# A change to a kernel

A Trainium2 kernel in raw Bass. Each change is traced through the code before it is run; then its result is given, and at the end why.

## The inputs

From the reference program:

~~~python
kernel_name = 'mk_adj_ffn_d1_adj_r2_c386f8'
~~~

The reference program's inputs, by name, type and shape:

~~~text
x: float32 [64, 128, 128]
adj: int32 [64, 128, 128]
L0_gnn_weight: float32 [3, 128, 128]
L0_gnn_w_ih: float32 [384, 128]
L0_gnn_w_hh: float32 [384, 128]
L0_gnn_b_ih: float32 [384]
L0_gnn_b_hh: float32 [384]
L0_ffn_W1: float32 [128, 512]
L0_ffn_b1: float32 [512]
L0_ffn_Wg: float32 [512, 8]
L0_ffn_bg: float32 [8]
L0_ffn_Wd: float32 [8, 512, 128]
L0_ffn_bd: float32 [8, 128]
~~~

## The kernel

This version passes the check below. Parts that the changes do not touch are left out, as marked.

~~~python
import concourse.bass as bass
from concourse import mybir
from contextlib import ExitStack
fp32 = mybir.dt.float32
f32r = mybir.dt.float32r
bf16 = mybir.dt.bfloat16
i32 = mybir.dt.int32
u32 = mybir.dt.uint32
ALU = mybir.AluOpType
ACT = mybir.ActivationFunctionType
AX = mybir.AxisListType
P = 128
GR = 4
NT = GR * P
LAYERS = 3
QUAD = 4
UNITS = QUAD * LAYERS
def build(nc, x, adj, W, w_ih, w_hh, b_ih, b_hh, W1, b1, Wg, bg, Wd, bd, out):
    GRAPHS = x.shape[0]
    GROUPS = GRAPHS // GR
# ... lines 21 to 33 left out
    SGROUPS = -(-SLOTS // GR)
    FINE = SGROUPS - 3
    RING = 6
    NOBODY = 1 << 20
    EARLY = 8
    ACT_ROWS = 3
    EARLY_SG = (EARLY * GR - E + 1) // GR
    EARLY_SLOTS = EARLY_SG * GR
    LATE_SLOTS = SLOTS - EARLY_SLOTS
# ... lines 43 to 45 left out
    with ctx:
# ... lines 47 to 50 left out
        ident = sb("ident", [P, P])
        half = sb("half", [P, QUAD * GR])
        before = sb("before", [P, P], bf16)
# ... lines 54 to 74 left out
        hn_hi, hn_lo = sb("hn_hi", [P, 2, NT], f32r), sb("hn_lo", [P, 2, NT], f32r)
# ... lines 76 to 79 left out
        xn = sb("xn", [P, QUAD, NT])
# ... lines 81 to 104 left out
        esum, rsum = sb("esum", [P, 1]), sb("rsum", [P, 1])
        used = sb("used", [P, E + 1])
        room, shift = sb("room", [P, E]), sb("shift", [P, E])
        first_used = sb("first_used", [P, 1])
        tab = sb("tab", [P, 3])
        tables = sb("tables", [1, 3, P], i32)
        row_tab, wd_tab, bd_tab = (tables[:, k, :] for k in range(3))
        pad_tab = sb("pad_tab", [1, E], i32)
        padrow = sb("padrow", [P, ROW])
        adj_f = adj_i[:, :, :].rearrange("p g n -> p (g n)").bitcast(fp32)
        HT = adj_f[:, 0:2 * KC * NT].rearrange("p (b k n) -> p b k n", b=2, k=KC)
        rows = adj_f[:, 2 * KC * NT:2 * KC * NT + RING * GR * ROW].rearrange(
            "p (b s r) -> p b s r", b=RING, s=GR)
        home = sb("home", [P, SGROUPS, GR], u32)
        yb = r_sb[:, :, :].rearrange("p b (s c) -> p b s c", s=GR)
        yo = cand[:, :, :].rearrange("p b (s c) -> p b s c", s=GR)
        bank = [ctx.enter_context(nc.psum_tensor(f"bank{i}", [P, NT], fp32)) for i in range(8)]
# ... lines 122 to 127 stand in the diff
        b_in = sem("b_in")
        x_in, adj_in = [sem("x_in"), sem("x_in_odd")], [sem("adj_in"), sem("adj_in_odd")]
        passed = sem("passed")
        blank_ok = sem("blank_ok")
        c_id, c_msk, c_gp, c_dv = sem("c_id"), sem("c_msk"), sem("c_gp"), sem("c_dv")
        hh_tr, ih_tr, wl_tr, wt_sb, wf_ps = (sem(n) for n in ("hh_tr", "ih_tr", "wl_tr", "wt_sb", "wf_ps"))
        whi_done, wlo_done = sem("whi_done"), sem("wlo_done")
        w1_hi_done, w1_lo_done = sem("w1_hi_done"), sem("w1_lo_done")
        hh_ps, r_ps, z_ps, in_ps, ag_ps, t_ps, f_ps = (
            sem(n) for n in ("hh_ps", "r_ps", "z_ps", "in_ps", "ag_ps", "t_ps", "f_ps"))
        aghi_ok, r_ok, z_ok, n_ok, hnhi_ok, hthi_ok, h0_ok, h0hi_ok, x0hi_ok = (
            sem(n) for n in ("aghi_ok", "r_ok", "z_ok", "n_ok", "hnhi_ok", "hthi_ok", "h0_ok", "h0hi_ok", "x0hi_ok"))
        aglo_ok, h_ok, hnlo_ok, h0lo_ok, rhn_ok, cand_ok, x1_ok, adj_ok = (
            sem(n) for n in ("aglo_ok", "h_ok", "hnlo_ok", "h0lo_ok", "rhn_ok", "cand_ok", "x1_ok", "adj_ok"))
        bn_ok, mv_ok, var_ok, rstd_ok, xn_ok, shift_ok = (
            sem(n) for n in ("bn_ok", "mv_ok", "var_ok", "rstd_ok", "xn_ok", "shift_ok"))
        diff_ok, zd_ok, htlo_ok, x0lo_ok, x0lo_first = (
            sem(n) for n in ("diff_ok", "zd_ok", "htlo_ok", "x0lo_ok", "x0lo_first"))
        g_bn, g_mv, g_rstd, g_xn, g_t, g_xhi, g_xlo, g_w1, g_h, g_lg, g_lgT = (
            sem("g_" + n) for n in ("bn", "mv", "rstd", "xn", "t", "xhi", "xlo", "w1", "h", "lg", "lgT"))
        g_dve, g_sh, g_oh, g_th, g_rk, g_prob, g_pos, g_out, g_pdve, g_place, g_base = (
# ... lines 149 to 152 left out
        tb, t_ch, tab_ps, tab_ok, pad_ok = sem("tb"), sem("t_ch"), sem("tab_ps"), sem("tab_ok"), sem("pad_ok")
        t_made, t_ends, t_zero, t_used, t_late = (sem("t_" + n) for n in ("made", "ends", "zero", "used", "late"))
        e_in, e_xn, e_t, e_xhi, e_xlo, e_w1, e_h, e_y, e_yb, e_yo, e_out = (
            sem("e_" + n) for n in ("in", "xn", "t", "xhi", "xlo", "w1", "h", "y", "yb", "yo", "out"))
# ... lines 157 to 159 left out
        def hold(eng, s, value):
            if not isinstance(value, int) or value > 0:
                eng.wait_ge(s, value)
# ... lines 163 to 169 left out
        KINDS = {"all": (0, 1, 2), "first": (0,), "later": (1, 2), "inner": (0, 1), "last": (2,)}
        def layer(u):
            return (u % UNITS) // QUAD
        def exists(u):
            return 0 <= u < UN
        def first(u):
            return exists(u) and layer(u) == 0
        def made(kind, u):
            return sum(1 for v in range(u + 1) if layer(v) in KINDS[kind])
        def group(u):
            return (u // UNITS) * QUAD + u % QUAD
        def graph0(u):
            return group(u) * GR
        def ahead(s):
            return (3, 3, 2, 1, 3) if s < 3 else (9, 8, 5, 2, 2)
        STATS, SCALE, NORMAL, SPLIT, EDGES = range(5)
        EARLY_STATS = GROUPS - QUAD
        GATE_STATS = 3 + UNITS
# ... lines 188 to 194 stand in the diff
        def landed(n, ways):
            return (n // ways + 1) * (GR * 16)
        def inside(s, n):
            return 0 <= s < n
        def routed(s):
            return (s - 3) // 2 if s % 2 and inside(s - 3, GROUPS) else None
        def placed(s):
            return (s - 4) // 2 if s % 2 == 0 and inside(s - 4, GROUPS) else None
        FFN_LOADS = 16 * 6
        def slots(sg):
            return min(GR, SLOTS - sg * GR)
        def cols(sg):
            return slots(sg) * P
        def sent(half):
            return sum(slots(sg) for sg in range(SGROUPS) if sg % 2 == half)
        block = ctx.enter_context(nc.Block())
        @block.sync
        def _(sp):
# ... lines 213 to 244 left out
            sp.wait_ge(tab_ok, 1)
            sp.wait_ge(g_early, EARLY * GR * 16)
# ... lines 247 to 254 left out
            sp.wait_ge(tab_ok, 2)
            sp.wait_ge(g_late, (GROUPS - EARLY) * GR * 16)
# ... lines 257 to 262 left out
        def _(pool):
            nc.gpsimd.memset(ident[:], 0.0).then_inc(c_id, 1)
# ... lines 265 to 268 left out
            nc.gpsimd.affine_select(out=ident[:], in_=ident[:], compare_op=ALU.not_equal, fill=1.0, base=0,
# ... lines 270 to 278 left out
            nc.gpsimd.iota(slot_i[:], [[0, 1]], base=0, channel_multiplier=1).then_inc(c_gp, 1)
            nc.gpsimd.memset(padrow[:, 0:TOKEN], 0.0).then_inc(c_gp, 1)
            nc.gpsimd.memset(padrow[:, TOKEN:ROW], float(NOBODY)).then_inc(c_gp, 1)
            pool.wait_ge(c_gp, 8)
            nc.gpsimd.memset(used[:, E:E + 1], 0.0).then_inc(t_zero, 1)
            def first_rows_low(u):
                hold(pool, x0hi_ok, made("first", u))
                nc.gpsimd.tensor_tensor(hn_lo[:, u % 2, :], xn[:, u % QUAD, :],
                                        hn_hi[:, u % 2, :].bitcast(fp32), ALU.subtract).then_inc(x0lo_ok, 1)
            def old_state(u):
                g, b = u % QUAD, u % 2
                hold(pool, n_ok, made("all", u))
                nc.gpsimd.tensor_tensor(diff[:, b, :], hT[:, g, :], n_sb[:, b, :], ALU.subtract).then_inc(diff_ok, 1)
                hold(pool, diff_ok, made("all", u))
                nc.gpsimd.tensor_tensor(diff[:, b, :], z_sb[:, g, :], diff[:, b, :], ALU.mult).then_inc(zd_ok, 1)
            def first_step(s):
                if s == 0:
                    first_rows_low(1)
# ... lines 297 to 303 stand in the diff
                    old_state(1)
                    state_low(0)
            def state_low(u):
                hold(pool, hthi_ok, made("inner", u))
                nc.gpsimd.tensor_tensor(hT_lo[:, u % QUAD, :], hT[:, u % QUAD, :], hT_hi[:, u % QUAD, :].bitcast(fp32),
                                        ALU.subtract).then_inc(htlo_ok, 1)
            def step_gnn(s):
                if first(s + 1):
                    first_rows_low(s + 1)
                if exists(s - 1):
                    old_state(s - 1)
                u = s + ahead(s)[SCALE]
                if first(u):
                    row_scale(u)
                u = s - 2
                if exists(u) and layer(u) < LAYERS - 1:
                    state_low(u)
                if s in (2 * UNITS, 3 * UNITS, 4 * UNITS):
                    row_scales(s // UNITS - 2)
            def row_scale(u):
                var = mv[:, u % QUAD, :, 1]
                hold(pool, mv_ok, made("first", u))
# ... lines 326 to 329 left out
                hold(pool, var_ok, made("first", u))
                nc.gpsimd.tensor_tensor(var, var, half[:, 0:GR], ALU.pow).then_inc(rstd_ok, 1)
                if u >= ACT_UNITS:
                    pool.wait_ge(shift_ok, 2 * (made("first", u) - ACT_UNITS) - 1)
                    pool.wait_ge(rstd_ok, made("first", u))
# ... lines 335 to 347 left out
            def gate_step(s):
                if s == 3:
                    row_scales(QUADS - 1)
                q = placed(s)
                if q is not None:
                    if q == 0:
                        pool.wait_ge(g_tok, 1)
                    pool.wait_ge(g_prob, q + 1)
                    pool.wait_ge(g_pos, q + 1)
                    settle(pool)
                    for j in range(DUO):
                        nc.gpsimd.indirect_dma_start(
                            out=sorted_rows, out_offset=bass.IndirectOffsetOnAxis(ap=pos[:, q, j:j + 1], axis=0),
                            in_=xrow[:, q * DUO + j, :], in_offset=None).then_inc(
                                g_early if q * DUO < EARLY * GR else g_late, 16)
# ... lines 363 to 379 left out
            for s in range(3, GROUPS + 3):
                gate_step(s)
            for s in range(1, SGROUPS + 1):
                step(s)
                if s in RETIRE:
                    nc.gpsimd.drain()
        @block.tensor
        def _(pe):
# ... lines 388 to 391 left out
            def weight_turned(k, o, done):
                for j in range(3):
                    last = nc.tensor.transpose(o[:, j * P:(j + 1) * P], wraw[:, 3 * k + j, :], ident[:])
                last.then_inc(done, 1)
            def fused(l):
                nc.tensor.matmul(WF[l][:, 0:3 * P], wT[:, 3 + l, :], wT[:, 0:3, :].rearrange("p g e -> p (g e)"),
                                 start=True, stop=True).then_inc(wf_ps, 1)
            def unit_turned(u):
                if layer(u) == 0:
                    hold(pe, xn_ok, made("first", u))
                    src = xn
                else:
                    hold(pe, h_ok, made("all", u - 4))
                    src = hT
                hold(pe, h0_ok, made("first", u - 1))
                for j in range(GR):
                    last = nc.tensor.transpose(pT[:, j * P:(j + 1) * P], src[:, u % QUAD, j * P:(j + 1) * P], ident[:])
                last.then_inc(t_ps, 1)
            def neighbours(u):
# ... lines 411 to 417 stand in the diff
                for j in range(GR):
                    c = slice(j * P, (j + 1) * P)
                    nc.tensor.matmul(pAG[:, c], hn_hi[:, u % 2, c], A[:, u % QUAD, c], start=True, stop=False)
                    last = nc.tensor.matmul(pAG[:, c], hn_lo[:, u % 2, c], A[:, u % QUAD, c], start=False, stop=True)
                last.then_inc(ag_ps, 1)
            def rehearse(count):
                for _ in range(count):
                    nc.tensor.matmul(pAG[:], blank[:, 0:P], blank[:], start=True, stop=True)
            def opening():
                pe.wait_ge(blank_ok, 1)
                rehearse(11)
                pe.wait_ge(c_id, 2)
                pe.wait_ge(hh_in, 16)
                weight_turned(1, pZ, hh_tr)
                pe.wait_ge(ih_in, 16)
                weight_turned(0, pR, ih_tr)
                pe.wait_ge(wl_in, 16)
# ... lines 435 to 442 left out
            def step_gnn(s):
                g, b = s % QUAD, s % 2
                if exists(s):
                    if layer(s) == 0:
                        hold(pe, h0hi_ok, made("first", s))
                        hold(pe, h0lo_ok, made("first", s))
# ... lines 449 to 458 left out
                if exists(u) and layer(u) == LAYERS - 1:
                    hold(pe, h_ok, made("all", u))
                    hold(pe, x1_ok, made("last", u - 1))
                    for j in range(GR):
                        last = nc.tensor.transpose(pF[:, j * P:(j + 1) * P], hT[:, u % QUAD, j * P:(j + 1) * P], ident[:])
# ... lines 464 to 475 left out
                    if s == QUAD:
                        pe.wait_ge(whi_done, LAYERS + 1)
                        pe.wait_ge(wlo_done, LAYERS + 1)
                    for k, (o, done) in enumerate(((pR, r_ps), (pZ, z_ps), (pGI, in_ps))):
                        if k == 2:
                            hold(pe, cand_ok, made("all", s - 1))
                        w = slice(k * P, (k + 1) * P)
                        three(o[:], wf_hi[:, layer(s), w], wf_lo[:, layer(s), w], ag_hi[:, b, :], ag_lo[:, b, :],
                              start=(k == 2), stop=True).then_inc(done, 1)
                if s < FIRST_STEPS:
                    unit_turned(u)
                if s == 0:
                    fused(1)
                    fused(2)
                if exists(u):
                    neighbours(u)
            def turned(g):
# ... lines 493 to 500 stand in the diff
                last.then_inc(g_t, 1)
            HB = (pR, pZ, pGH, pGI)
            def hidden(xb, chunks, done, n=NT):
                for k in chunks:
                    w = slice(k * P, (k + 1) * P)
                    three(HB[k][:, 0:n], w1_hi[:, w], w1_lo[:, w], hT_hi[:, xb, 0:n], hT_lo[:, xb, 0:n],
                          start=True, stop=True).then_inc(done, 1)
# ... lines 508 to 513 stand in the diff
                if s == GROUPS:
                    rows_ready(0)
                    pe.wait_ge(g_h, GROUPS * KC - 2)
                    hidden(0, (0, 1), e_w1)
                    turned_rows(1)
                if inside(s, GROUPS):
                    if s == 0:
                        pe.wait_ge(w1_hi_done, 1)
                        pe.wait_ge(w1_lo_done, 1)
                        for read in (r_ok, z_ok, rhn_ok, cand_ok):
                            pe.wait_ge(read, UN)
                    pe.wait_ge(g_xhi, s + 1)
                    pe.wait_ge(g_xlo, s + 1)
                    hold(pe, g_h, s * KC - 2)
                    hidden(s % 2, (0, 1), g_w1)
                if inside(s - 1, GROUPS):
                    if s == 1:
                        pe.wait_ge(ffn_in, FFN_LOADS)
                    pe.wait_ge(g_h, s * KC)
                    pair, half_of = (s - 1) // 2, slice((s - 1) % 2 * P, ((s - 1) % 2 + 1) * P)
                    hold(pe, g_lgT, pair - 1)
                    for k in range(KC):
                        quarter = HT[:, (s - 1) % 2, k, :].rearrange("p (g q t) -> p q g t", g=GR, q=P // CT)
                        for q in range(P // CT):
                            last = nc.tensor.matmul(LG[pair % 2][q * CT:(q + 1) * CT, half_of], wg_sb[:, k, :], quarter[:, q, :, :],
                                                    start=(k == 0), stop=(k == KC - 1), tile_position=(0, q * CT))
                    last.then_inc(g_lg, 1)
                if inside(s, GROUPS):
                    hold(pe, g_h, s * KC)
                    hidden(s % 2, (2, 3), g_w1)
                if s == GROUPS:
                    pe.wait_ge(g_h, GROUPS * KC)
                    hidden(0, (2, 3), e_w1)
                q = routed(s)
                if q is not None:
                    if q == 0:
                        pe.wait_ge(c_msk, 3)
                        pe.wait_ge(x1_ok, GROUPS)
                    pe.wait_ge(g_oh, q + 1)
                    hold(pe, g_pos, q)
                    nc.tensor.matmul(pF[:, 0:(DUO + 1) * E], before[:], oh[:, q % 2, :, :].rearrange("p g e -> p (g e)"),
                                     start=True, stop=False)
                    for j in range(1, DUO + 1):
                        last = nc.tensor.matmul(pF[:, j * E:(DUO + 1) * E], ones[:],
                                                oh[:, q % 2, 0:DUO + 1 - j, :].rearrange("p g e -> p (g e)"),
                                                start=False, stop=(j == DUO))
# ... lines 560 to 571 stand in the diff
                pe.wait_ge(e_xhi, sg + 1)
                pe.wait_ge(e_xlo, sg + 1)
# ... lines 574 to 581 stand in the diff
            held = []
            def weights_at(sg):
                if sg == 0:
                    pe.wait_ge(tab_ok, 1)
                if sg == EARLY_SG:
                    pe.wait_ge(tab_ok, 2)
                return places(mybir.EngineType.PE, wd_tab, sg, (E - 1) * KC * P)
            def expert(sg, j, o, at):
                for k in range(KC):
                    last = nc.tensor.matmul(o, HT[:, sg % 2, k, j * P:(j + 1) * P], wd_sb[:, bass.ds(at + k * P, P)],
                                            start=(k == 0), stop=(k == KC - 1))
# ... lines 593 to 601 stand in the diff
                    hidden(s % 2, (0, 1), e_w1)
                    at = weights_at(s - 1)
                    hidden(s % 2, (2, 3), e_w1)
                    if s == SGROUPS - 2:
                        held.append(weights_at(s))
                if inside(s + 1, SGROUPS):
                    turned_rows(s + 1)
                if inside(s - 1, SGROUPS):
                    o = (pX, pAG)[(s - 1) % 2]
                    if s - 1 < 2:
                        pe.wait_ge(g_lgT, PAIRS - 1 + (s - 1))
                    pe.wait_ge(e_h, s * KC)
                    if s - 1 < FINE:
                        hold(pe, e_yb, (s - 2) * GR)
                        for j in range(GR):
                            last = expert(s - 1, j, o[:, j * P:(j + 1) * P], at[j])
                        last.then_inc(e_y, GR)
# ... lines 619 to 622 left out
                one, two = SGROUPS - 2, SGROUPS - 1
                at_one = held[0]
                rows_ready(two)
                slot_alone(one, 0, at_one)
                hidden(two % 2, (0,), e_w1, cols(two))
                at_two = weights_at(two)
                slot_alone(one, 1, at_one)
                hidden(two % 2, (1, 2), e_w1, cols(two))
                slot_alone(one, 2, at_one)
                hidden(two % 2, (3,), e_w1, cols(two))
                slot_alone(one, 3, at_one)
                pe.wait_ge(e_h, SGROUPS * KC)
                for j in range(slots(two)):
                    slot_alone(two, j, at_two)
            opening()
            for s in range(UN):
                step_gnn(s)
# ... lines 640 to 649 stand in the diff
            step(2)
            table(2)
            for s in range(3, SGROUPS - 1):
                step(s)
            last_rows()
        @block.scalar
        def _(act):
            act.dma_start(wraw[:, 0:3, :], w_ih.rearrange("(g p) e -> p g e", p=P)).then_inc(ih_in, 16)
            act.dma_start(wraw[:, 6:9, :], W.rearrange("l d e -> d l e")).then_inc(wl_in, 16)
            act.dma_start(bi[:], b_ih.rearrange("(k p) -> p k", p=P), allow_slow_non_contiguous=True).then_inc(b_in, 16)
            act.dma_start(bh[:], b_hh.rearrange("(k p) -> p k", p=P), allow_slow_non_contiguous=True).then_inc(b_in, 16)
            def fused_high(l):
                act.wait_ge(wf_ps, l + 1)
                nc.scalar.activation(wf_hi[:, l, :], WF[l][:, 0:3 * P], ACT.Copy).then_inc(whi_done, 1)
            def opening():
                act.wait_ge(blank_ok, 1)
                nc.scalar.activation(wake[:], blank[:, 0:1], ACT.Sigmoid)
# ... lines 667 to 674 left out
                nc.scalar.activation(hT_hi[:, 0, :], pT[:], ACT.Copy).then_inc(h0hi_ok, 1)
                fused_high(0)
                act.wait_ge(h0lo_ok, 1)
                nc.scalar.activation(hT[:, 0, :], pT[:], ACT.Copy).then_inc(h0_ok, 1)
# ... lines 679 to 681 left out
            def normalise(u):
                act.wait_ge(shift_ok, 2 * (made("first", u) - ACT_UNITS))
                for j in range(GR):
                    last = nc.scalar.activation(xn[:, u % QUAD, j * P:(j + 1) * P], xres[:, graph0(u) + j, :], ACT.Identity,
                                                bias=shift_by[:, u % QUAD, j:j + 1], scale=mv[:, u % QUAD, j, 1:2])
                last.then_inc(xn_ok, 1)
            def gate_rows(g, part):
                act.wait_ge(g_shift, 2 * (g // QUAD + 1))
                for j in (2 * part, 2 * part + 1):
                    at = g * GR + j
                    last = nc.scalar.activation(xn[:, g % 4, j * P:(j + 1) * P], xres[:, at, :], ACT.Identity,
# ... lines 693 to 695 left out
            def rows_high(u):
                hold(act, xn_ok, made("first", u))
                nc.scalar.activation(hn_hi[:, u % 2, :], xn[:, u % QUAD, :], ACT.Copy).then_inc(x0hi_ok, 1)
            def rows_turned_high(u):
                hold(act, t_ps, made("all", u))
                nc.scalar.activation(hT_hi[:, u % QUAD, :], pT[:], ACT.Copy).then_inc(h0hi_ok, 1)
# ... lines 702 to 707 left out
            def step_gnn(s):
                b, u = s % 2, s + 1
                if exists(s):
                    hold(act, ag_ps, made("all", s))
                    nc.scalar.activation(ag_hi[:, b, :], pAG[:], ACT.Copy).then_inc(aghi_ok, 1)
# ... lines 713 to 727 left out
                if s >= 3 and first(s + ahead(s)[NORMAL]):
# ... lines 729 to 731 left out
                if exists(u) and s >= FIRST_STEPS:
                    if layer(u) == 0:
                        rows_turned_high(u)
                    else:
                        hold(act, t_ps, made("all", u))
                        nc.scalar.activation(hn_hi[:, u % 2, :], pT[:], ACT.Copy).then_inc(hnhi_ok, 1)
# ... lines 738 to 742 left out
                if first(u):
                    act.wait_ge(h0lo_ok, made("first", u))
                    nc.scalar.activation(hT[:, u % QUAD, :], pT[:], ACT.Copy).then_inc(h0_ok, 1)
# ... lines 746 to 752 left out
                if s >= 3 and first(s + ahead(s)[SPLIT]):
# ... lines 754 to 757 left out
            def turned_high(g):
                act.wait_ge(g_t, g + 1)
                nc.scalar.activation(hT_hi[:, g % 2, :], pT[:], ACT.Copy).then_inc(g_xhi, 1)
# ... lines 761 to 765 left out
            def gate_step(s):
                if s > 0 and inside(s + 1, GROUPS):
                    turned_high(s + 1)
                if s + 1 == GROUPS:
                    expert_high(0)
                if s == GROUPS:
                    gelus(0, 0, (0, 1), e_w1, e_h)
                    expert_high(1)
                if inside(s, GROUPS):
                    hold(act, g_lg, s - 1)
                    gelus(s % 2, s, (0, 1), g_w1, g_h)
                if s == 0:
                    turned_high(1)
                    new_state(UN - 1)
                if inside(s + 3, GROUPS):
                    gate_rows(s + 3, 0)
                q = routed(s)
                if q is not None:
                    b = q % 2
                    act.wait_ge(g_sh, q + 1)
                    hold(act, g_prob, q - 1)
                    nc.scalar.activation(th[:, b, :, :], sh[:, b, :, :], ACT.Tanh, scale=0.5).then_inc(g_th, 1)
                if inside(s, GROUPS):
                    gelus(s % 2, s, (2, 3), g_w1, g_h)
                if s == GROUPS:
                    gelus(0, 0, (2, 3), e_w1, e_h)
            def expert_high(sg):
                n = cols(sg)
                act.wait_ge(e_t, sg + 1)
                nc.scalar.activation(hT_hi[:, sg % 2, 0:n], pT[:, 0:n], ACT.Copy).then_inc(e_xhi, 1)
# ... lines 796 to 803 left out
            for s in range(GROUPS + 2):
                gate_step(s)
# ... lines 806 to 808 left out
        def _(dve):
            tt, ts = nc.vector.tensor_tensor, nc.vector.tensor_scalar
# ... lines 811 to 819 left out
            def row_moments(u):
                dve.wait_ge(bn_ok, made("first", u))
# ... lines 822 to 824 left out
            def normalise(u, j):
                return stt(xn[:, u % QUAD, j * P:(j + 1) * P], xres[:, graph0(u) + j, :], mv[:, u % QUAD, j, 0:1],
                           mv[:, u % QUAD, j, 1:2].to_broadcast([P, P]), ALU.subtract, ALU.mult)
# ... lines 828 to 837 left out
                for j in range(GR):
                    last = nc.vector.bn_aggr(xrow[:, g * GR + j, MEAN:PROB], gstats[:, g % 2, j, :])
                last.then_inc(g_mv, 1)
            def gate_normal(g, j):
                at = g * GR + j
                return stt(xn[:, g % 4, j * P:(j + 1) * P], xres[:, at, :], xrow[:, at, MEAN:RSTD],
                           xrow[:, at, RSTD:PROB].to_broadcast([P, P]), ALU.subtract, ALU.mult)
            def turned_low(g):
                dve.wait_ge(g_xhi, g + 1)
                tt(hT_lo[:, g % 2, :], pT[:], hT_hi[:, g % 2, :].bitcast(fp32), ALU.subtract).then_inc(g_xlo, 1)
            def adjacency(u):
                dve.wait_ge(adj_in[group(u) % 2], (group(u) // 2 + 1) * 16)
                ts(A[:, u % QUAD, :].rearrange("p (g n) -> p g n", g=GR),
                   adj_i[:, graph0(u):graph0(u) + GR, :], 0, None, ALU.not_equal).then_inc(adj_ok, 1)
            def first_rows_low(u):
                dve.wait_ge(h0hi_ok, made("first", u))
                tt(hT_lo[:, u % QUAD, :], pT[:], hT_hi[:, u % QUAD, :].bitcast(fp32), ALU.subtract).then_inc(h0lo_ok, 1)
# ... lines 855 to 867 stand in the diff
                fused_low(0)
                row_stats(1, range(GR))
                row_moments(1)
            def first_step(s):
                u = s + 1
                neighbours_low(s)
                if s == 0:
                    adjacency(1)
                    dve.wait_ge(b_in, 32)
                    tt(bsum[:], bi[:], bh[:], ALU.add).then_inc(c_dv, 1)
                    row_stats(2, (0, 1))
                    normal_rows(1)
                if s == 1:
# ... lines 881 to 886 stand in the diff
                candidate(s)
                if s == 0:
                    row_stats(2, (2, 3))
                    row_moments(2)
                first_rows_low(u)
                if s == 1:
                    fused_low(1)
                    fused_low(2)
                if s == 2:
                    state(0)
            def neighbours_low(u):
                hold(dve, aghi_ok, made("all", u))
                tt(ag_lo[:, u % 2, :], pAG[:], ag_hi[:, u % 2, :].bitcast(fp32), ALU.subtract).then_inc(aglo_ok, 1)
            def reset(u):
                hold(dve, r_ok, made("all", u))
                stt(cand[:, u % 2, :], pGH[:], bh[:, 2:3], r_sb[:, u % 2, :], ALU.add, ALU.mult).then_inc(rhn_ok, 1)
            def candidate(u):
                hold(dve, in_ps, made("all", u))
                hold(dve, rhn_ok, made("all", u))
                tt(cand[:, u % 2, :], pGI[:], cand[:, u % 2, :], ALU.add).then_inc(cand_ok, 1)
            def state(u):
                hold(dve, zd_ok, made("all", u))
                tt(hT[:, u % QUAD, :], n_sb[:, u % 2, :], diff[:, u % 2, :], ALU.add).then_inc(h_ok, 1)
            def normal_rows(u):
                dve.wait_ge(rstd_ok, made("first", u))
# ... lines 912 to 914 left out
            def step_gnn(s):
                look = ahead(s)
                measured, edges = s + look[STATS], s + look[EDGES]
                def residual(u):
                    hold(dve, f_ps, made("last", u))
                    gx = xres[:, graph0(u):graph0(u) + GR, :]
                    tt(gx, pF[:].rearrange("p (g n) -> p g n", g=GR), gx, ALU.add).then_inc(x1_ok, 1)
                def rows_low(u):
                    if layer(u) == 0:
                        hold(dve, h0hi_ok, made("first", u))
                        tt(hT_lo[:, u % QUAD, :], pT[:], hT_hi[:, u % QUAD, :].bitcast(fp32), ALU.subtract).then_inc(h0lo_ok, 1)
                    else:
                        hold(dve, hnhi_ok, made("later", u))
                        tt(hn_lo[:, u % 2, :], pT[:], hn_hi[:, u % 2, :].bitcast(fp32), ALU.subtract).then_inc(hnlo_ok, 1)
# ... lines 929 to 934 left out
                if first(measured):
                    row_stats(measured, (0, 1))
                if s > 3 and first(measured - 1):
# ... lines 938 to 946 left out
                if first(measured):
                    row_stats(measured, (2, 3))
                if first(edges):
# ... lines 950 to 958 left out
            def between(s):
# ... lines 960 to 966 left out
                if w == 1:
                    dve.wait_ge(w1_hi_done, 1)
                    tt(w1_lo[:], w1raw[:], w1_hi[:].bitcast(fp32), ALU.subtract).then_inc(w1_lo_done, 1)
# ... lines 970 to 976 left out
            def gate_step(s):
# ... lines 978 to 991 left out
                if route is not None:
# ... lines 993 to 997 left out
                    tt(lg, lgT[:, b, :, 0:E], bg_bc[:].unsqueeze(1).to_broadcast([P, DUO, E]), ALU.add).then_inc(g_lg4, 1)
# ... lines 999 to 1001 left out
                    tt(sh[:, b, :, :], lg, mx[:, b, :].unsqueeze(2).to_broadcast([P, DUO, E]),
                       ALU.subtract).then_inc(g_sh, 1)
                    dve.wait_ge(g_sh, q + 1)
                    stt(mt[:, b, :, :], sh[:, b, :, :], 0.0, rev[:], ALU.is_ge, ALU.mult).then_inc(g_dve, 1)
                    dve.wait_ge(g_dve, q * ROUTE + 2)
                    red(mv8[:, b, :], mt[:, b, :, :], AX.X, ALU.max).then_inc(g_dve, 1)
                    dve.wait_ge(g_dve, q * ROUTE + 3)
                    tt(oh[:, b, 0:DUO, :], mt[:, b, :, :], mv8[:, b, :].unsqueeze(2).to_broadcast([P, DUO, E]),
                       ALU.is_equal).then_inc(g_oh, 1)
                if place is not None:
                    q, d = place, place % 2
                    dve.wait_ge(g_rk, q + 1)
                    tt(rk[:, d, :, :], pF[:, 0:DUO * E].rearrange("p (g e) -> p g e", g=DUO),
                       base[:].unsqueeze(1).to_broadcast([P, DUO, E]), ALU.add).then_inc(g_place, 1)
                    dve.wait_ge(g_place, q * PLACE + 1)
                    tt(base[:], pF[:, DUO * E:(DUO + 1) * E], base[:], ALU.add).then_inc(g_base, 1)
                    tt(rk[:, d, :, :], rk[:, d, :, :], oh[:, d, 0:DUO, :], ALU.mult).then_inc(g_place, 1)
                    dve.wait_ge(g_place, q * PLACE + 2)
                    red(posf[:, d, :], rk[:, d, :, :], AX.X, ALU.add).then_inc(g_place, 1)
                    dve.wait_ge(g_place, q * PLACE + 3)
                    nc.vector.tensor_copy(pos[:, q, :], posf[:, d, :]).then_inc(g_pos, 1)
                if turn:
                    turned_low(s + 1)
                if s + 1 in (GROUPS, GROUPS + 1):
                    split_rows(s + 1 - GROUPS)
                if s == EARLY + 3:
                    full_blocks_placed()
                if route is not None:
                    dve.wait_ge(g_th, q + 1)
                    ts(den[:, b, :, :], th[:, b, :, :], -1.0, 1.0, ALU.mult, ALU.add).then_inc(g_pdve, 1)
                if norm:
                    dve.wait_ge(g_rstd, (s + 3) // QUAD + 1)
                    gate_normal(s + 3, 2)
                if route is not None:
                    dve.wait_ge(g_pdve, q * SOFT + 1)
                    nc.vector.reciprocal(num[:, b, :, :], den[:, b, :, :]).then_inc(g_pdve, 1)
                if norm:
                    gate_normal(s + 3, 3).then_inc(g_xn, 1)
                if route is not None:
                    dve.wait_ge(g_pdve, q * SOFT + 2)
                    stt(ex[:, b, :, :], th[:, b, :, :], 1.0, num[:, b, :, :], ALU.add, ALU.mult).then_inc(g_pdve, 1)
                    dve.wait_ge(g_pdve, q * SOFT + 3)
                    red(ssum[:, b, :], ex[:, b, :, :], AX.X, ALU.add).then_inc(g_pdve, 1)
                    dve.wait_ge(g_pdve, q * SOFT + 4)
                    nc.vector.reciprocal(xrow[:, q * DUO:(q + 1) * DUO, PROB], ssum[:, b, :]).then_inc(g_prob, 1)
                if place is not None:
                    dve.wait_ge(g_base, place + 1)
# ... lines 1049 to 1055 stand in the diff
                nc.vector.tensor_copy(ni[:], nf[:]).then_inc(t_ch, 1)
                dve.wait_ge(t_ch, 4)
                ts(ni[:], ni[:], 7, None, ALU.arith_shift_right).then_inc(t_ch, 1)
                dve.wait_ge(t_ch, 5)
                nc.vector.tensor_copy(nblk[:], ni[:]).then_inc(t_ch, 1)
                dve.wait_ge(t_ch, 6)
                tt(cumt[:], tri[:], nblk[:].unsqueeze(1).to_broadcast([P, E, E]), ALU.mult).then_inc(t_ch, 1)
                ts(skip[:], nblk[:], float(-P), float(REGION), ALU.mult, ALU.add).then_inc(t_ch, 1)
                dve.wait_ge(t_ch, 8)
                red(cum[:], cumt[:], AX.X, ALU.add).then_inc(t_ch, 1)
                dve.wait_ge(t_ch, 9)
                ts(le[:], cum[:], slot[:, 0:1], None, ALU.is_le).then_inc(t_ch, 1)
                tt(room[:], nblk[:], cum[:], ALU.subtract).then_inc(t_ch, 1)
            def full_blocks_placed():
                dve.wait_ge(t_ch, 11)
                red(esum[:], le[:], AX.X, ALU.add).then_inc(t_ch, 1)
                tt(cum[:], le[:], skip[:], ALU.mult).then_inc(t_ch, 1)
                dve.wait_ge(t_ch, 13)
                red(rsum[:], cum[:], AX.X, ALU.add).then_inc(t_ch, 1)
                ts(tab[:, 1:2], esum[:], float(E - 1), float(KC * P), ALU.min, ALU.mult).then_inc(t_made, 1)
                ts(tab[:, 2:3], esum[:], float(E - 1), float(P), ALU.min, ALU.mult).then_inc(t_made, 1)
# ... lines 1077 to 1079 left out
                ts(tab[:, 0:1], rsum[:], float(E * REGION), None, ALU.min).then_inc(t_made, 1)
                ts(room[:], room[:], float(EARLY_SLOTS), 0.0, ALU.add, ALU.max).then_inc(t_used, 1)
                dve.wait_ge(t_used, 1)
                dve.wait_ge(t_zero, 1)
                tt(used[:, 0:E], room[:], nblk[:], ALU.min).then_inc(t_used, 1)
                dve.wait_ge(t_used, 2)
                tt(shift[:], used[:, 1:E + 1], used[:, 0:E], ALU.subtract).then_inc(t_used, 1)
# ... lines 1087 to 1089 left out
            def rest():
                nc.vector.tensor_copy(pad_tab[:], base[0:1, :]).then_inc(t_ends, 1)
                tt(nf[:], base[:], ecap[:], ALU.subtract).then_inc(t_late, 1)
# ... lines 1093 to 1099 left out
                tt(nblk[:], nf[:], used[:, 0:E], ALU.subtract).then_inc(t_late, 1)
                dve.wait_ge(t_late, 5)
                tt(cumt[:], tri[:], nblk[:].unsqueeze(1).to_broadcast([P, E, E]), ALU.mult).then_inc(t_late, 1)
# ... lines 1103 to 1106 left out
                tt(skip[:], skip[:], shift[:], ALU.add).then_inc(t_late, 1)
# ... lines 1108 to 1111 left out
                tt(cum[:], le[:], skip[:], ALU.mult).then_inc(t_late, 1)
                dve.wait_ge(t_late, 12)
                red(rsum[:], cum[:], AX.X, ALU.add).then_inc(t_late, 1)
                ts(tab[:, 1:2], esum[:], float(E - 1), float(KC * P), ALU.min, ALU.mult).then_inc(t_made, 1)
                ts(tab[:, 2:3], esum[:], float(E - 1), float(P), ALU.min, ALU.mult).then_inc(t_made, 1)
# ... lines 1117 to 1119 left out
                ts(tab[:, 0:1], rsum[:], first_used[:, 0:1], float(E * REGION), ALU.add, ALU.min).then_inc(t_made, 1)
            def split_rows(sg):
                n = cols(sg)
                dve.wait_ge(e_xhi, sg + 1)
                tt(hT_lo[:, sg % 2, 0:n], pT[:, 0:n], hT_hi[:, sg % 2, 0:n].bitcast(fp32), ALU.subtract).then_inc(e_xlo, 1)
            def rows_normal(sg):
# ... lines 1126 to 1128 left out
                for j in range(slots(sg)):
                    ts(xn[:, b, j * P:(j + 1) * P], rows[:, r, j, 0:P], rows[:, r, j, MEAN:MEAN + 1],
                       rows[:, r, j, RSTD:RSTD + 1], ALU.subtract, ALU.mult).then_inc(e_xn, 1)
            def step(s):
                fine = s - 1 >= FINE
# ... lines 1134 to 1137 left out
                if inside(s - 1, SGROUPS):
                    b, r = (s - 1) % 2, (s - 1) % RING
                    o = (pX, pAG)[b]
                    if s >= 3:
                        dve.wait_ge(e_out[b], landed(s - 3, 2))
                    if s - 1 == 0:
                        dve.wait_ge(tab_ok, 1)
                    if s - 1 == EARLY_SG:
                        dve.wait_ge(tab_ok, 2)
                    at = places(mybir.EngineType.DVE, bd_tab, s - 1, (E - 1) * P)
                    nc.vector.tensor_copy(home[:, s - 1, 0:slots(s - 1)], rows[:, r, 0:slots(s - 1), TOKEN]).then_inc(e_home, 1)
                    def product(j, y):
                        tt(yb[:, b, j, :], y, bd_bc[:, bass.ds(at[j], P)], ALU.add).then_inc(e_yb, 1)
                    def result(j):
                        dve.wait_ge(e_yb, (s - 1) * GR + j + 1)
                        stt(yo[:, b, j, :], yb[:, b, j, :], rows[:, r, j, PROB:PROB + 1], rows[:, r, j, 0:P],
                            ALU.mult, ALU.add).then_inc(e_yo, 1)
                    if fine:
                        for j in range(slots(s - 1)):
                            n = (s - 1) * GR + j
                            dve.wait_ge(e_y, n + 1)
                            product(j, YB[(n - FINE * GR) % 3][:, 0:P])
                            result(j)
                            if j == 0 and inside(s + 1, SGROUPS):
                                split_rows(s + 1)
                    else:
                        dve.wait_ge(e_y, s * GR)
                        product(0, o[:, 0:P])
                        for j in range(1, GR):
# ... lines 1167 to 1173 stand in the diff
            for s in range(FIRST_STEPS, UN):
                step_gnn(s)
            for s in range(3):
                step_gnn(UN + s)
                gate_step(s)
            for s in range(3, EARLY + 3):
# ... lines 1180 to 1186 stand in the diff
            gate_step(GROUPS - 1)
            rows_normal(1)
            gate_step(GROUPS)
            rows_normal(2)
            gate_step(GROUPS + 1)
            step(1)
            gate_step(GROUPS + 2)
            rest()
            step(2)
            tabled(EARLY_SLOTS, LATE_SLOTS, 2)
            for s in range(3, SGROUPS + 1):
                step(s)
_INS = ['x', 'adj', 'L0_gnn_weight', 'L0_gnn_w_ih', 'L0_gnn_w_hh', 'L0_gnn_b_ih', 'L0_gnn_b_hh',
        'L0_ffn_W1', 'L0_ffn_b1', 'L0_ffn_Wg', 'L0_ffn_bg', 'L0_ffn_Wd', 'L0_ffn_bd']
def kernel(**inputs):
    import numpy as _np
    import concourse.bacc as _bacc
# ... lines 1204 to 1216 left out
~~~

## The check

Each version is built for the chip and then run in the instruction-level simulator with its race detector on. The run must end, and the outputs must be finite and agree with the reference within bounds. A version can fail by a data race, a semaphore race, a deadlock, NaN or inf, wrong values, a read of memory that it has not written, or a refusal by the build. The simulator fills memory that was never written with NaN and refuses most reads of bytes that still belong to an earlier tile.

## Change 1, to the kernel above

~~~diff
--- before.py
+++ after.py
@@ -122,6 +122,7 @@
         pR, pZ, pGH, pGI, pAG, pT, pF, pX = bank
         WF = (pGI, pF, pX)
         LG = (pX, pAG)
+        TAB = pF[0:1, P:4 * P]
         hh_in, ih_in, wl_in = sem("hh_in"), sem("ih_in"), sem("wl_in")
         ffn_in = sem("ffn_in")
         padded = sem("padded")
@@ -188,7 +189,8 @@
         def before_gate(g):
             return GATE_STATS + (g // QUAD) * UNITS + (g % QUAD) * 2
         FIRST_STEPS = 3
-        RETIRE = (9, 12, 15)
+        RETIRE = (6, 12)
+        DVE_LOW = (0, 2)
         ACT_UNITS = 2
         FFN_WEIGHTS = UN - 9
         GATE_ROWS = UN - 7
@@ -297,7 +299,6 @@
                     row_scale(2)
                 if s == 1:
                     row_scale(3)
-                    first_rows_low(2)
                     old_state(0)
                 if s == 2:
                     first_rows_low(3)
@@ -411,7 +412,10 @@
                 if layer(u) == 0:
                     hold(pe, adj_ok, made("first", u))
                     hold(pe, x0hi_ok, made("first", u))
-                    pe.wait_ge(x0lo_ok, made("first", u) - 1) if u else pe.wait_ge(x0lo_first, 1)
+                    if u in DVE_LOW:
+                        pe.wait_ge(x0lo_first, DVE_LOW.index(u) + 1)
+                    else:
+                        pe.wait_ge(x0lo_ok, made("first", u) - sum(v < u for v in DVE_LOW))
                 else:
                     hold(pe, hnhi_ok, made("later", u))
                     hold(pe, hnlo_ok, made("later", u))
@@ -493,8 +497,6 @@
                 pe.wait_ge(g_xn_act, g + 1)
                 if g >= ACT_ROWS:
                     pe.wait_ge(g_xn, g - ACT_ROWS + 1)
-                if g == EARLY + 5:
-                    pe.wait_ge(tab_ok, 1)
                 hold(pe, g_xlo, g)
                 for j in range(GR):
                     last = nc.tensor.transpose(pT[:, j * P:(j + 1) * P], xn[:, g % 4, j * P:(j + 1) * P], ident[:])
@@ -508,6 +510,8 @@
             def gate_step(s):
                 if inside(s + 1, GROUPS):
                     turned(s + 1)
+                if s == EARLY + 4:
+                    table(1)
                 if s + 1 == GROUPS:
                     hold(pe, g_xlo, GROUPS)
                     turned_rows(0)
@@ -560,12 +564,9 @@
                     last.then_inc(g_rk, 1)
             def table(n):
                 pe.wait_ge(t_made, n * 3)
-                if n == 1:
-                    pe.wait_ge(g_xlo, EARLY + 5)
-                else:
-                    pe.wait_ge(e_xlo, 4)
+                hold(pe, tab_ok, n - 1)
                 for k in range(3):
-                    last = nc.tensor.matmul(pT[0:1, k * P:(k + 1) * P], tab[:, k:k + 1], ident[:],
+                    last = nc.tensor.matmul(TAB[:, k * P:(k + 1) * P], tab[:, k:k + 1], ident[:],
                                             start=True, stop=True)
                 last.then_inc(tab_ps, 1)
             def rows_ready(sg):
@@ -574,8 +575,6 @@
                 hold(pe, e_h, sg * KC)
             def turned_rows(sg):
                 pe.wait_ge(e_xn, sg * GR + slots(sg))
-                if sg == 4:
-                    pe.wait_ge(tab_ok, 2)
                 for j in range(slots(sg)):
                     last = nc.tensor.transpose(pT[:, j * P:(j + 1) * P], xn[:, sg % 2, j * P:(j + 1) * P], ident[:])
                 last.then_inc(e_t, 1)
@@ -593,9 +592,10 @@
                 return last
             def slot_alone(sg, j, at):
                 n = sg * GR + j
-                hold(pe, e_yb, n - 2 if n >= FINE * GR + 3 else FINE * GR)
+                k = n - FINE * GR
+                hold(pe, e_yb, n - 2 if k >= 3 else (0, (FINE - 1) * GR, FINE * GR)[k])
                 expert(sg, j, YB[(n - FINE * GR) % 3][:, 0:P], at[j]).then_inc(e_y, 1)
-            YB = (pF, pX, pAG)
+            YB = (pF, pAG, pX)
             def step(s):
                 if inside(s, SGROUPS):
                     rows_ready(s)
@@ -640,10 +640,7 @@
             for s in range(3):
                 step_gnn(UN + s)
                 gate_step(s)
-            for s in range(3, EARLY + 4):
-                gate_step(s)
-            table(1)
-            for s in range(EARLY + 4, GROUPS + 1):
+            for s in range(3, GROUPS + 1):
                 gate_step(s)
             step(1)
             gate_step(GROUPS + 1)
@@ -855,13 +852,15 @@
             def fused_low(l):
                 dve.wait_ge(whi_done, l + 2)
                 tt(wf_lo[:, l, :], WF[l][:, 0:3 * P], wf_hi[:, l, :].bitcast(fp32), ALU.subtract).then_inc(wlo_done, 1)
+            def rows_low_early(u):
+                dve.wait_ge(x0hi_ok, made("first", u))
+                tt(hn_lo[:, u % 2, :], xn[:, u % QUAD, :], hn_hi[:, u % 2, :].bitcast(fp32), ALU.subtract).then_inc(x0lo_first, 1)
             def opening():
                 row_stats(0, range(GR))
                 row_moments(0)
                 normal_rows(0)
                 adjacency(0)
-                dve.wait_ge(x0hi_ok, 1)
-                tt(hn_lo[:, 0, :], xn[:, 0, :], hn_hi[:, 0, :].bitcast(fp32), ALU.subtract).then_inc(x0lo_first, 1)
+                rows_low_early(0)
                 dve.wait_ge(whi_done, 1)
                 tt(whh_lo[:], pZ[:, 0:3 * P], whh_hi[:].bitcast(fp32), ALU.subtract).then_inc(wlo_done, 1)
                 first_rows_low(0)
@@ -881,6 +880,7 @@
                     row_stats(3, range(GR))
                     row_moments(3)
                     adjacency(2)
+                    rows_low_early(2)
                 if s == 2:
                     adjacency(3)
                 reset(s)
@@ -1049,7 +1049,7 @@
             def tabled(first, count, nth):
                 dve.wait_ge(tab_ps, nth)
                 nc.vector.tensor_copy(tables[:, :, first:first + count],
-                                      pT[0:1, 0:3 * P].rearrange("o (k p) -> o k p", k=3)[:, :, 0:count]).then_inc(tab_ok, 1)
+                                      TAB.rearrange("o (k p) -> o k p", k=3)[:, :, 0:count]).then_inc(tab_ok, 1)
             def full_blocks_counted():
                 tt(nf[:], base[:], ecap[:], ALU.subtract).then_inc(t_ch, 1)
                 dve.wait_ge(t_ch, 3)
@@ -1167,7 +1167,7 @@
                             product(j, o[:, j * P:(j + 1) * P])
                             result(j - 1)
                         result(GR - 1)
-            YB = (pF, pX, pAG)
+            YB = (pF, pAG, pX)
             opening()
             for s in range(FIRST_STEPS):
                 first_step(s)
@@ -1180,7 +1180,6 @@
                 gate_step(s)
             full_blocks_counted()
             gate_step(EARLY + 3)
-            tabled(0, EARLY_SLOTS, 1)
             for s in range(EARLY + 4, GROUPS - 1):
                 gate_step(s)
             rows_normal(0)
~~~

### Trace

1. Hunks in order.
 - `TAB = pF[0:1, P:4 * P]`: partition 0, fp32 columns 128–511 of bank pF.
 - `RETIRE` becomes (6, 12); `DVE_LOW = (0, 2)` is new.
 - Pool `first_step(1)` loses `first_rows_low(2)`.
 - PE `neighbours` waits on `x0lo_first` for u in (0, 2), otherwise on `x0lo_ok` with a corrected count.
 - PE `turned` loses `tab_ok` ≥ 1 at g = 13.
 - PE `gate_step` calls `table(1)` at s = 12.
 - `table` writes TAB instead of pT and holds `tab_ok` ≥ n−1.
 - `turned_rows(4)` loses `tab_ok` ≥ 2.
 - `slot_alone` waits and the `YB` order change on PE.
 - The PE main loop loses its separate `table(1)` and becomes one range.
 - DVE gains `rows_low_early`, used for units 0 and 2.
 - `tabled` reads TAB.
 - `YB` changes on DVE.
 - The DVE main sequence loses `tabled(0, EARLY_SLOTS, 1)`.

2. Low rows of unit 2. Pool's remaining `first_rows_low` calls in the opening steps are u = 1 at s = 0 and u = 3 at s = 2. DVE writes `hn_lo[:, 0, :]` for u = 0 and again for u = 2, each after `x0hi_ok` ≥ made("first", u), that is 1 and 3. PE waits `x0lo_first` ≥ 1 and ≥ 2 respectively. For u = 1 the count is 2 − 1 = 1; for u = 3 it is 4 − 2 = 2; for u = 12 (the next first-layer unit) it is 5 − 2 = 3. Pool increments 1, 2, 3 in that order, so the numbers agree.

3. Does the DVE write of `hn_lo[:, 0]` for u = 2 overtake PE's read for u = 0? DVE `first_step(1)` begins with `neighbours_low(1)`, which holds `aghi_ok` ≥ 2. That follows `ag_ps` ≥ 2, raised by unit 1's last neighbour matmul, and PE matmuls complete in program order by the Trainium skill's page on TensorE. Unit 0's read is earlier on that queue, so it is done. The operands are SBUF tensors at the same start partition, which is legal for VectorE.

4. Two of the last-row banks change. FINE = SGROUPS − 3, so k = 0, 1, 2 use pF, pAG, pX, with waits of 0, (FINE−1)·GR and FINE·GR. Both engines carry the same tuple `(pF, pAG, pX)`. The bodies use o = (pX, pAG)[sg % 2]; whether pAG belongs to FINE−2 depends on SGROUPS, whose derivation is left out (lines 21–33). Parity stays undecided here.

5. Table 1 on PE. At s = EARLY + 4 = 12, after `turned(13)`, `table(1)` waits `t_made` ≥ 3. DVE raises that in `full_blocks_placed` during its step 11. The hold `tab_ok` ≥ 0 emits nothing, because `hold` skips values that are not positive. Three matmuls write TAB and raise `tab_ps` to 1. Each output is one partition by 128 fp32 columns, within bank pF, so the form is legal.

6. Question: does anything else use pF then? DVE at s = 12 has placed(12) = 4 and reads `pF[:, 0:DUO * E]` and `pF[:, DUO * E:(DUO + 1) * E]` after `g_rk` ≥ 5. The rank matmul for q = 4 was issued by PE at s = 11. PE's `table(1)` has no `g_pos` wait, and `turned(13)` waits only for `g_xn_act` ≥ 14, `g_xn` ≥ 11 and `g_xlo` ≥ 13, the last of which DVE raises in step 11. So the bank pF write on partition 0 is not ordered against that DVE read of the same bank. In likely timing `table(1)` runs soon after `t_made`, while DVE still has the softmax part of step 11 ahead, so an actual overlap is possible but not certain. Columns overlap only if (DUO+1)·E exceeds 128, and E is left out.

7. Who consumes `tab_ps` = 1? The only printed definition that waits on it is `tabled`, with `dve.wait_ge(tab_ps, nth)`, and the same function holds the printed increment of `tab_ok`. The old main sequence had two calls: `tabled(0, EARLY_SLOTS, 1)` after `gate_step(EARLY + 3)`, and `tabled(EARLY_SLOTS, LATE_SLOTS, 2)` after `step(2)`. The diff removes the first.

8. Question: is it re-added somewhere, as `table(1)` was on PE? Added lines on DVE are the `rows_low_early` definition, its two calls, the TAB read and the YB tuple. None calls `tabled`. The hunk offsets run on consistently (+1, +2, +1, +4, … back to 1049→1049, 1167→1167, 1180→1180), so no hunk is hidden. An unchanged hidden call with nth 1 would have made the passing version raise `tab_ok` three times, at odds with its waits of 1 and 2 for the early and late halves. The call is simply gone.

9. Run forward. `tab_ok` stays 0 after DVE step 11. SP reaches `sp.wait_ge(tab_ok, 1)`, printed ahead of `g_early`, and stops. PE reaches `weights_at(0)` in `step(1)`, which does `pe.wait_ge(tab_ok, 1)`, and stops if it gets that far. DVE reaches `step(1)`, where s − 1 == 0 gives `dve.wait_ge(tab_ok, 1)`.

10. Could the second call supply the increment? `tabled(EARLY_SLOTS, LATE_SLOTS, 2)` comes after `step(1)` and `step(2)` on the same DVE queue. DVE is held at `step(1)` by a semaphore that only its own later instruction would raise. It cannot get there; VectorE's queue is strict FIFO. Moreover that call needs `tab_ps` ≥ 2, and PE's `table(2)` now does `hold(pe, tab_ok, 1)`, closing a second cycle. DVE may stop sooner, at `rows_normal(0)`, if its left-out wait needs rows loaded by SP; the result is the same.

11. The remaining removed waits: `g_xlo` and `e_xlo` in `table`, `tab_ok` in `turned` and `turned_rows(4)` guarded pT, which table rows no longer occupy. Those removals close by the move to TAB. `RETIRE` only changes the Pool drains, which now stand at 6 and 12 instead of 9, 12 and 15; line-level effects on DMA slots are left out.

12. Weighing. The unordered pF access in step 6 is real on paper but depends on timing, or on a column count that is not printed. The missing producer of `tab_ok` = 1 is certain on every schedule: SP, PE and DVE wait on a value that only a DVE instruction behind its own wait could raise. The forecast is a hang.

Verdict before the run: it deadlocks (chance of passing: 3 in 100).

### Result

The version failed with a data race.

~~~text
PsumBankConflict: PSUM bank conflict (core 0): DVE READ(bank6) and the earlier PE WRITE(bank6) both use PSUM bank 6, partitions 0-31, and nothing orders them: the earlier instruction is PE instruction #1955 and engine DVE is only synchronized with PE instructions through #1948.
Prior Instruction I-5023 :  PE Matmult out=[dt.float32@bank6_set+384:[[512, 1], [1, 128]]] in=[dt.float32@ident_set:[[128, 128], [1, 128]], dt.float32@tab_set+2:[[3, 128], [1, 1]]] start_tensor_calc=True stop_tensor_calc=True tile_size=(128, 32) tile_position=(0, 0)  update:S[tab_ps]++1
Current Instruction I-10510 : DVE TensorTensor wait:S[g_rk]>=5 out=[dt.float32@rk_set:[[128, 128], [1, 64]]] in=[dt.float32@bank6_set:[[512, 128], [1, 64]], dt.float32@base_set:[[8, 128], [0, 8], [1, 8]]] op=AluOpType.add  update:S[g_place]++1
~~~

## Trying a fix

Step 6 found it: PE #1955, `table(1)` writing bank6 (`pF`), is unordered with DVE's `g_rk` ≥ 5 read, DVE knowing PE only through #1948. PE needs `g_pos` ≥ 5 first. Steps 7–10's missing `tabled` must return after `gate_step(12)`, before `g_oh` = 6 permits PE's next `pF` write.

~~~diff
--- before.py
+++ after.py
@@ -512,4 +512,5 @@
                     turned(s + 1)
                 if s == EARLY + 4:
+                    pe.wait_ge(g_pos, placed(s) + 1)
                     table(1)
                 if s + 1 == GROUPS:
@@ -1181,5 +1182,7 @@
             full_blocks_counted()
             gate_step(EARLY + 3)
-            for s in range(EARLY + 4, GROUPS - 1):
+            gate_step(EARLY + 4)
+            tabled(0, EARLY_SLOTS, 1)
+            for s in range(EARLY + 5, GROUPS - 1):
                 gate_step(s)
             rows_normal(0)
~~~

The fifth `g_pos` follows both rank reads, and `turned(13)`, which DVE's step 12 needs, is ahead of the new wait. The message's #1948 shows that the rank read needs nothing later from PE. `tabled` then gets `tab_ps` = 1 and ends before `g_oh` = 6. The remaining risk is a second fault in the bank order of the last rows, whose parity rests on left-out sizes, or in the changed Pool drains; a pass is likelier. Chance of passing: 84 in 100.

The patched version passed the check.

The pass confirms the two edits together: the wait on `g_pos` cures the bank fault, and the `tabled` call supplies the missing `tab_ok` = 1. Neither was run alone, and the patched version was not run on a chip. The try's "PE needs `g_pos` ≥ 5" is stricter than the bank rule: `g_base` ≥ 5, raised by the second rank read, already follows both reads (not run). PE's `hidden(0, (0, 1), g_w1)` of step 12 now queues behind DVE's placement. `tabled` could also stand inside DVE's step 12, right after the fifth `g_pos`.

## Why change 1 failed

The deciding rule is in the Trainium skill's PSUM page: accesses by two engines to one bank and 32-partition quadrant must be ordered, disjoint columns included. By that page a chip can raise `PSUM_COLLISION` and give the reader wrong data (not run). Before the change the table rows were in pT, guarded by waits on `g_xlo` and `tab_ok`, so this pair did not exist.

The trace in hindsight. Step 6 found the pair, then step 12 demoted it as dependent "on timing, or on a column count that is not printed". Neither matters: the checker asks for an order, which step 6 had shown missing, and disjoint columns do not excuse the pair.

The ranking also ignored position. The pF pair occurs at s = 12; the waits on `tab_ok` in PE's `weights_at(0)` and DVE's `step(1)` come only after `gate_step(GROUPS)`. SP may block sooner, but nothing printed makes PE or DVE wait for it before s = 12. So the race is met before those waits.

The hang of steps 7 to 10 was not reached (not run). It stands on the printed lines: no call with nth 1 remained. The patched version puts `tabled(0, EARLY_SLOTS, 1)` back after `gate_step(EARLY + 4)`, so it does not have that fault.

To carry over. When a scratch result moves into a PSUM bank that another engine still reads or writes, check that each access of that engine is ordered before or after the new ones, by bank and 32-partition quadrant, not by columns. Rank an unordered pair above a later hang if the program reaches it first.
